# A change to a kernel

A Trainium2 kernel in raw Bass. Each change is traced through the code before it is run; then its result is given, and at the end why.

## The inputs

From the reference program:

~~~python
kernel_name = 'mk_xattn_ffn_d2_seqx_r8_9e6200'
~~~

The reference program's inputs, by name, type and shape:

~~~text
x: float32 [16, 256, 128]
ctx_512: float32 [16, 64, 64]
L0_xattn_Wk: float32 [128, 128]
L0_xattn_bk: float32 [128]
L0_xattn_Wq: float32 [128, 128]
L0_xattn_bq: float32 [128]
L0_xattn_Wv: float32 [128, 128]
L0_xattn_bv: float32 [128]
L0_xattn_Wck: float32 [64, 128]
L0_xattn_bck: float32 [128]
L0_xattn_Wcq: float32 [128, 128]
L0_xattn_bcq: float32 [128]
L0_xattn_Wcv: float32 [64, 128]
L0_xattn_bcv: float32 [128]
L0_xattn_Wp: float32 [128, 128]
L0_xattn_bp: float32 [128]
L0_ffn_w1_w: float32 [512, 128]
L0_ffn_w1_s: float32 [512]
L0_ffn_w2_w: float32 [512, 128]
L0_ffn_w2_s: float32 [512]
L0_ffn_h1_w: float32 [512, 512]
L0_ffn_h1_s: float32 [512]
L0_ffn_h2_w: float32 [512, 512]
L0_ffn_h2_s: float32 [512]
L0_ffn_w3_w: float32 [128, 512]
L0_ffn_w3_s: float32 [128]
L1_xattn_ln1_g: float32 [128]
L1_xattn_ln1_b: float32 [128]
L1_xattn_ln2_g: float32 [128]
L1_xattn_ln2_b: float32 [128]
L1_xattn_a1_wq: float32 [16, 128, 32]
L1_xattn_a1_wk: float32 [16, 128, 32]
L1_xattn_a1_wv: float32 [16, 128, 32]
L1_xattn_a1_li1_w: float32 [512, 128]
L1_xattn_a1_li1_b: float32 [128]
L1_xattn_a1_lnx_g: float32 [128]
L1_xattn_a1_lnx_b: float32 [128]
L1_xattn_a1_lny_g: float32 [128]
L1_xattn_a1_lny_b: float32 [128]
L1_xattn_a1_ln3_g: float32 [128]
L1_xattn_a1_ln3_b: float32 [128]
L1_xattn_a1_li2_w: float32 [128, 512]
L1_xattn_a1_li2_b: float32 [512]
L1_xattn_a1_li3_w: float32 [512, 128]
L1_xattn_a1_li3_b: float32 [128]
L1_xattn_a2_wq: float32 [16, 128, 32]
L1_xattn_a2_wk: float32 [16, 64, 32]
L1_xattn_a2_wv: float32 [16, 64, 32]
L1_xattn_a2_li1_w: float32 [512, 128]
L1_xattn_a2_li1_b: float32 [128]
L1_xattn_a2_lnx_g: float32 [128]
L1_xattn_a2_lnx_b: float32 [128]
L1_xattn_a2_lny_g: float32 [64]
L1_xattn_a2_lny_b: float32 [64]
L1_xattn_a2_ln3_g: float32 [128]
L1_xattn_a2_ln3_b: float32 [128]
L1_xattn_a2_li2_w: float32 [128, 512]
L1_xattn_a2_li2_b: float32 [512]
L1_xattn_a2_li3_w: float32 [512, 128]
L1_xattn_a2_li3_b: float32 [128]
L1_ffn_gate_w: float32 [8, 128]
L1_ffn_gate_b: float32 [8]
L1_ffn_w1: float32 [8, 128, 512]
L1_ffn_b1: float32 [8, 512]
L1_ffn_w2: float32 [8, 512, 128]
L1_ffn_b2: float32 [8, 128]
~~~

## The kernel

This version passes the check below. Parts that the changes do not touch are left out, as marked.

~~~python
from collections import namedtuple
from contextlib import ExitStack, contextmanager
import numpy as np
import concourse.bass as bass
from concourse import mybir
from concourse.alu_op_type import AluOpType as ALU
F32 = mybir.dt.float32
F16 = mybir.dt.float16
BF16 = mybir.dt.bfloat16
U32 = mybir.dt.uint32
I32 = mybir.dt.int32
ACT = mybir.ActivationFunctionType
X = mybir.AxisListType.X
P = 128
B, T, C, CC, TC = 16, 256, 128, 64, 64
TILES = B * T // P
H = 16
HID = 512
# ... lines 19 to 31 left out
    def sb(self, name, shape, dt=F32, ctx=None):
        return (ctx or self.ctx).enter_context(self.nc.sbuf_tensor(name, shape, dt))
# ... lines 34 to 42 left out
        before = self.nc.snapshot_sems()
# ... lines 44 to 58 left out
    for _ in range(products):
# ... lines 60 to 63 left out
    pr.ident = pr.sb("ident", [P, P])
    pr.ident16 = pr.sb("ident16", [P, P], F16)
    pr.identb = pr.sb("identb", [P, P], BF16)
    pr.hide_later = pr.sb("hide_later", [P, 4, P], BF16)
    pr.pow_half = pr.sb("pow_half", [P, 8])
    pr.pow_one = pr.sb("pow_one", [P, 8])
    pr.ones = pr.sb("ones", [P, P])
# ... lines 71 to 84 left out
    pr.first = pr.sb("first", [P, 8])
# ... lines 86 to 91 left out
    def __init__(self, pr, name, tiles, mem, twice=False, add=False, old=None):
        self.nc, self.tiles, self.twice, self.add = pr.nc, tiles, twice, add
# ... lines 94 to 105 left out
    def vector_stats(self, n, src, rows=P):
        v, tiles = self.nc.vector, self.tiles
# ... lines 108 to 119 left out
    def gpsimd_rstd(self, n, rows=P):
        g = self.nc.gpsimd
        mv, tmp, r = self.mv[0:rows], self.tmp[0:rows], self.rstd[0:rows, :]
        half, minus = self.pow_half[0:rows, 0:self.tiles], self.pow_one[0:rows, 0:self.tiles]
        if self.add:
            g.wait_ge(self.aggr_done, n + 1)
            g.tensor_scalar(tmp[:, 0, :], mv[:, :, 1], EPS, None, ALU.add).then_inc(self.var_ready, 1)
        g.wait_ge(self.var_ready, n + 1)
        if not self.twice:
            g.tensor_tensor(r, tmp[:, 0, :], half, ALU.pow).then_inc(self.rstd_ready, 1)
            return
        g.tensor_tensor(tmp[:, 1, :], tmp[:, 0, :], minus, ALU.pow)
        g.tensor_tensor(r, tmp[:, 0, :], half, ALU.pow).then_inc(self.pow_done, 1)
        g.wait_ge(self.pow_done, 4 * n + 1)
        g.tensor_tensor(tmp[:, 2, :], mv[:, :, 1], tmp[:, 1, :], ALU.mult).then_inc(self.pow_done, 1)
        g.wait_ge(self.pow_done, 4 * n + 2)
        g.tensor_scalar(tmp[:, 2, :], tmp[:, 2, :], EPS, None, ALU.add).then_inc(self.pow_done, 1)
        g.wait_ge(self.pow_done, 4 * n + 3)
        g.tensor_tensor(tmp[:, 1, :], tmp[:, 2, :], half, ALU.pow).then_inc(self.pow_done, 1)
        g.wait_ge(self.pow_done, 4 * n + 4)
        g.tensor_tensor(r, r, tmp[:, 1, :], ALU.mult).then_inc(self.rstd_ready, 1)
    def vector_normalise(self, n, out, src, rows=P):
# ... lines 142 to 149 left out
        self.pr, self.mem, self.tag, self.tiles, self.loads = pr, mem, tag, {}, []
# ... lines 151 to 154 left out
    def start(self, engine=None):
        for to, source in self.loads:
# ... lines 157 to 173 left out
    def slot(self, use):
        return self.place[use] % self.size
# ... lines 176 to 180 left out
def l0_attention(pr, mem, ffn, meanwhile):
    nc, io, psum = pr.nc, pr.io, pr.psum
    D, G, W = 8, 4, 32
    NM = 3 * D
    HIDE = 30000.0
    SCALE = 1.0 / float(np.sqrt(D))
    U, M, NV = 10, 8, 5
# ... lines 188 to 195 left out
    res = pr.sb("a_res", [P, 2, C], F32, mem)
# ... lines 197 to 215 left out
    zT = [pr.sb(f"a_zT{i}", [P, T], F32, mem) for i in range(2)]
# ... lines 217 to 221 left out
    QT = [pr.sb(f"a_QT{i}", [P, 2, G, T], F16, mem) for i in range(3)]
    KT = [pr.sb(f"a_KT{i}", [P, G, T], F16, mem) for i in range(3)]
    KcT = [pr.sb(f"a_KcT{i}", [P, G, TC], F16, mem) for i in range(3)]
    V = [pr.sb(f"a_V{i}", [P, 2, H, W], F32, mem) for i in range(3)]
    Vc = [pr.sb(f"a_Vc{i}", [P, 2, 4, 2, W // 2], F32, mem) for i in range(3)]
    nm = pr.sb("a_nm", [P, 2, 4, 2, G], F16, mem)
    nmT = pr.sb("a_nmT", [W, T], F16, mem)
    prob = [pr.sb(f"a_prob{i}", [P, 2, 512], F32, mem) for i in range(5)]
# ... lines 230 to 237 left out
    z_ready, ctx_ready, high, khigh, low = (pr.sem("a_" + x) for x in ("z", "ctx", "high", "khigh", "low"))
    pro_full, pro_a, pro_v = (pr.sem("a_pro_" + x) for x in ("full", "a", "v"))
    max_full, max_done, nm_placed = pr.sem("a_max_full"), pr.sem("a_max"), pr.sem("a_nm_placed")
    st_full, exp_done, sel_done, av_done, ys_ready = (
        pr.sem("a_" + x) for x in ("st_full", "exp", "sel", "av", "ys"))
    den_ready, y_scaled, y_summed, x_done = (pr.sem("a_" + x) for x in ("den_ready", "y_scaled", "y_summed", "x_done"))
    SLOT = {"z": -28, "q0": -20, "q1": -16, "v": -14, "k": -15, "qk0": -24, "kc": -13, "ck": -23, "cv": -13,
            "qk1": -22, "nm": -3, "e0": 12, "e1": 13, "e2": 13, "e3": 18, "e4": 20}
    MAXIMA = {m: m - (12 if m < 5 else 11) for m in range(M)}
    FIRST, LAST = -4, B + 1
# ... lines 248 to 254 left out
    ring = Ring(2)
# ... lines 256 to 263 left out
    rows = lambda j: slice(W * j, W * j + W)
# ... lines 265 to 271 left out
        engine, count = ring.drain[use]
# ... lines 273 to 278 left out
        bank = bank_of(use)
# ... lines 280 to 285 left out
        elif kind in ("qk0", "qk1"):
# ... lines 287 to 292 left out
        elif kind in ("ck", "cv"):
# ... lines 294 to 300 left out
        elif kind in ("q0", "q1"):
# ... lines 302 to 360 left out
        first = score_bank(n, u)
# ... lines 362 to 391 left out
        kind, e, pair = maxima[m]
# ... lines 393 to 400 left out
        first = max_bank(n, m)
# ... lines 402 to 463 left out
        for use in projections(n, u):
# ... lines 465 to 501 left out
        kind, e, pair = maxima[m]
# ... lines 503 to 519 left out
    def vector_projection(use):
        kind, n = use
        bank = bank_of(use)
# ... lines 523 to 539 left out
        elif kind == "cv":
            for a in range(2):
                half = slice(TC * a, TC * a + TC)
                heads = lambda m: m[half, :].rearrange("p (j i a d) -> p i a j d", j=4, a=2, d=D)
# ... lines 544 to 549 left out
    def vector_epilogue(n, k, bank):
        flat = lambda m: m[:, :, :, :].rearrange("p t h d -> p (t h d)")
        if k < 2:
            heads = bank.rearrange("p (h w) -> p h w", w=W)
# ... lines 554 to 557 left out
        elif k == 2:
            heads = bank.rearrange("p (t w) -> p t w", w=W // 2)
# ... lines 560 to 576 left out
        for use in projections(n, u):
# ... lines 578 to 588 left out
        bank = bank_of(use)
# ... lines 590 to 593 left out
        elif kind in ("q0", "q1"):
# ... lines 595 to 617 left out
    def scalar_scores(n, u):
        unit = U * n + u
# ... lines 620 to 623 left out
        first = score_bank(n, u)
        nc.scalar.activation(prob[unit % 5][:, :, 0:width], psum[:, first:first + 2, 0:width], ACT.Exp,
                             scale=SCALE).then_inc(exp_done, 1)
    def scalar_values(n, use):
        nc.scalar.wait_ge(av_done, NV * n + (2, 4, 5)[use])
        if use == 0 and n >= 2:
            nc.scalar.wait_ge(pro_full, ring.full(("e2", n - 2)))
        nc.scalar.activation(ysT[n % 2][:, use, :], psum[:, 4 + use % 2, :], ACT.Copy).then_inc(ys_ready, 1)
# ... lines 632 to 635 left out
        for use, batch in batches(n, u, {0: 9, 1: 11, 2: 12}):
# ... lines 637 to 639 left out
        for use in projections(n, u):
# ... lines 641 to 666 left out
        unit = U * n + u
# ... lines 668 to 675 left out
        for _, batch in batches(n, u, {0: -34}):
            ln.gpsimd_rstd(batch)
        for _, batch in batches(n, u, {0: -30}):
# ... lines 679 to 693 left out
    for slot in (tensor_slot, vector_slot, scalar_slot, gpsimd_slot):
# ... lines 695 to 699 left out
class FirstFfn:
# ... lines 701 to 708 left out
        self.parts = {x: [pr.sb(f"f_{x}{half}", shape, F16, mem) for half in "hl"] for x, shape in self.shapes.items()}
        self.z = [pr.sb(f"f_z{i}", [P, 4, C], F32, mem) for i in range(2)]
        self.ln = LayerNorm(pr, "f_ln", 4, mem)
        self.high, self.low, self.z_ready, self.pro_full = (
            pr.sem("f_" + x) for x in ("high", "low", "z", "pro_full"))
# ... lines 714 to 717 left out
        for name, shape in self.shapes.items():
# ... lines 719 to 721 left out
    def gpsimd_split(self, i):
# ... lines 723 to 725 left out
        whole, high, low = (m[...] if k is None else m[:, k, :] for m in (self.w[name], *self.parts[name]))
# ... lines 727 to 737 left out
def l0_ffn(pr, mem, early, before, after, meanwhile):
    nc, psum = pr.nc, pr.psum
    w, parts, z, ln, z_ready, pro_full = early.w, early.parts, early.z, early.ln, early.z_ready, early.pro_full
    w.arrived(nc.scalar), w.arrived(nc.vector)
    nc.tensor.wait_ge(early.low, len(early.pieces))
    def pair(name, shape):
        return [pr.sb(f"f_{name}{x}", shape, F16, mem) for x in "hl"]
    spare = [pr.xo[:, 4 * i:4 * i + 4, :].rearrange("p t c -> p (t c)") for i in range(7)]
    gate, whole, zT, res = spare[0:2], spare[2:4], [], pr.xo[:, 24:28, :]
    for m in spare[4:6]:
        halves = m.bitcast(F16)
# ... lines 749 to 755 left out
    NB = TILES // 4
    SLOTS = 16
    LAST = SLOTS - 2
# ... lines 759 to 761 left out
    after.tokens_done, after.sums_free, after.done = added, y_out, LAST
# ... lines 763 to 772 left out
        ring = (0, 1, 4) if n == NB - 1 else (0, 1, 2, 3)
        return psum[:, ring[u % len(ring)], :]
    def tensor_product(n, u):
        p, bank = n % 2, bank_of(n, u)
# ... lines 777 to 805 left out
        bank = psum[:, 4, :]
# ... lines 807 to 816 left out
        bank = psum[:, 6, :]
# ... lines 818 to 823 left out
        to = slice(t * P, t * P + P)
# ... lines 825 to 848 left out
        bank = bank_of(n, 2 * m + 1)
# ... lines 850 to 910 left out
    def scalar_next(n, u):
        m, bank, out = u % 4, bank_of(n, u), outputs(u, n)
        scale = w[("h1_s", "h2_s")[u // 4 - 2]][:, m:m + 1]
# ... lines 914 to 933 left out
    def gpsimd_program():
        for s in range(before.tail, before.LAST + 1):
            before.gpsimd_slot(s)
        nc.gpsimd.wait_ge(before.av_done, before.values)
# ... lines 938 to 953 left out
    for name, rows in (("wq", C), ("wk", ck), ("wv", ck)):
        w.add(name, [rows, HID], (None, q(f"{pre}_{name}")))
    w.add("li1", [P, K4, C], (None, q(pre + "_li1_w")))
    for name, source, rows in (("gx", "lnx_g", C), ("bx", "lnx_b", C), ("gy", "lny_g", ck), ("by", "lny_b", ck)):
# ... lines 958 to 970 left out
def mha_ffn(pr, mem, tag, w, dst, tiles, old, before, meanwhile, after=None, routing=None):
    nc, psum, src = pr.nc, pr.psum, pr.xo
# ... lines 973 to 975 left out
    zT = [tiles[2], pr.sb(tag + "_zT1", [P, N4], F32, mem)]
    hT = [pr.sb(f"{tag}_hT{i}", [P, K4, N4], F32, mem) for i in range(2)]
    res = pr.sb(tag + "_res", [P, 4, C], F32, mem)
    ln = LayerNorm(pr, tag + "_ln", 4, mem, old=old)
    z_ready, pro_full, zT_ready = (pr.sem(f"{tag}_{x}") for x in ("z", "pro_full", "zT"))
    full, act_done, y_full, y_out, added = (pr.sem(f"{tag}_{x}") for x in ("full", "act", "y_full", "y_out", "added"))
    if routing:
        added, routing.before = routing.added, before
    NB, SLOTS = TILES // 4, 4
    LAST = NB + 2 if routing else NB
# ... lines 986 to 988 left out
        after.tokens_done, after.banks_free, after.banks_free_at, after.done = added, act_done, 4 * NB, -2
# ... lines 990 to 995 left out
    def tensor_program():
        for n in range(-1, LAST + 1):
            for slot in range(SLOTS):
# ... lines 999 to 1028 left out
                if slot == 3 and routed(n - 2):
                    routing.tensor_turn(n - 2)
    def tensor_closing(n, t):
        bank, to = psum[:, 4, :], slice(t * P, t * P + P)
        if t == 0:
            nc.tensor.wait_ge(act_done, 4 * (n + 1))
            if n:
# ... lines 1036 to 1041 stand in the diff
        if t == 3:
            inst.then_inc(y_full, 1)
    def vector_closing(n):
# ... lines 1045 to 1049 left out
        nc.vector.tensor_tensor(res[:, :, :], psum[:, 4, :].rearrange("p (t c) -> p t c", t=4),
                                w["b3"][:, :].unsqueeze(1).to_broadcast([P, 4, C]), ALU.add).then_inc(y_out, 1)
# ... lines 1052 to 1054 left out
        else:
            nc.vector.tensor_tensor(tokens, tokens, res[:, :, :], ALU.add).then_inc(added, 1)
# ... lines 1057 to 1066 left out
        for slot in slots:
# ... lines 1068 to 1071 left out
    def vector_program():
# ... lines 1073 to 1076 left out
        for n in range(LAST + 1):
            if n == 0:
                nc.vector.wait_ge(before.av_done, before.values)
# ... lines 1080 to 1103 left out
    def scalar_hidden(n, m):
# ... lines 1105 to 1107 left out
        nc.scalar.activation(hT[n % 2][:, m, :], psum[:, (4 * n + m) % 3, :], ACT.Gelu,
                             bias=w["b2"][:, m:m + 1]).then_inc(act_done, 1)
    def scalar_program():
        for n in range(-1, LAST + 1):
            for slot in range(SLOTS):
                if 0 <= n < NB:
                    scalar_hidden(n, slot)
                if 0 <= n + 1 < NB and slot == PRO:
# ... lines 1116 to 1118 left out
                    nc.scalar.activation(zT[(n + 1) % 2][:, :], psum[:, 3, :], ACT.Identity, bias=w["cols"][:, 1, :],
                                         scale=w["cols"][:, 0, :]).then_inc(zT_ready, 1)
# ... lines 1121 to 1126 left out
    def gpsimd_program():
# ... lines 1128 to 1131 left out
        for n in range(LAST + 1):
# ... lines 1133 to 1136 left out
            if n == 0:
                nc.gpsimd.wait_ge(before.av_done, before.values)
# ... lines 1139 to 1166 left out
class SelfAttention:
    U, G, D = 8, 4, 32
    SLOT = {"z": -18, "q0": -16, "k0": -16, "q1": -14, "k1": -14, "v0": -12, "v1": -12, "o": 22, "nm": -2}
    VALUES = {0: 3, 1: 5, 2: 7, 3: 9}
# ... lines 1171 to 1173 left out
    FIRST_MAX, FIRST, LAST = -9, -28, 8 * (B - 1) + 16
# ... lines 1175 to 1179 left out
    SCALE = float(D) ** -0.5
    def __init__(self, pr, mem, tag, w):
        self.pr, self.nc, self.w, self.tag = pr, pr.nc, w, tag
        G, H2 = self.G, range(3)
        sb = lambda name, shape, dt=F32: pr.sb(f"{tag}_{name}", shape, dt, mem)
        self.z = [sb(f"z{i}", [P, 2, C]) for i in range(2)]
        self.zi = sb("zi", [P, 2, C])
        self.zT = [sb("zTx", [P, T]), sb("zTy", [P, T])]
        self.zTh = [sb("zTxh", [P, T], F16), sb("zTyh", [P, T], F16)]
        self.zTl = [sb("zTxl", [P, T], F16), sb("zTyl", [P, T], F16)]
        self.halves = {x: [sb(f"{x}{half}", [P, HID], F16) for half in "hl"] for x in ("wq", "wk", "wv")}
        self.QT = [[sb(f"QT{half}{i}", [P, G, T], F16) for half in "hl"] for i in H2]
        self.KT = [[sb(f"KT{half}{i}", [P, G, T], F16) for half in "hl"] for i in H2]
        self.V = [sb(f"V{i}", [P, 2, HID]) for i in H2]
        self.nm = sb("nm", [P, 2, P], F16)
        self.group_row = sb("group_row", [P, G, P], F16)
        self.group_col = sb("group_col", [P, G, self.D])
        self.group = sb("group", [P, G])
        self.ln_in = LayerNorm(pr, tag + "_lni", 2, mem, twice=True)
        self.ln_x = LayerNorm(pr, tag + "_lnx", 2, mem)
        sem = lambda name: pr.sem(f"{tag}_{name}")
        self.split_high, self.split_low, self.z_there = sem("split_high"), sem("split_low"), sem("z_there")
        self.u_done, self.u_ready, self.z_ready, self.z_low = sem("u_done"), sem("u_ready"), sem("z"), sem("z_low")
        self.pro_full, self.pro_a, self.pro_v, self.high = sem("pro_full"), sem("pro_a"), sem("pro_v"), sem("high")
        self.max_full, self.max_done = sem("max_full"), sem("max")
        self.st_full, self.exp_done, self.sel_done = sem("st_full"), sem("exp"), sem("sel")
        self.sums_done, self.av_done, self.num_out = sem("sums_done"), sem("av"), sem("num")
        self.sums_out = sem("sums_out")
        self.rden_done, self.rb_there, self.oT_ready = sem("rden"), sem("rb"), sem("oT")
# ... lines 1209 to 1224 left out
    def parts(self, s, slots):
        pairs = [(part, *divmod(s - slot, self.U)) for part, slot in slots.items()]
        early = [(part, n) for part in slots if part in self.EARLY for n in (B - 2, B - 1) if s == self.U * n + self.EARLY[part]]
        if "o" in slots and s == self.U * (B - 3) + self.SOONER:
            early.append(("o", B - 3))
        return [(part, batch) for part, batch, rest in pairs
                if rest == 0 and 0 <= batch < B and (batch < B - 2 or part not in self.EARLY)
                and (part, batch) != ("o", B - 3)] + early
# ... lines 1233 to 1240 left out
    def vector_prepare(self):
        v, G, done = self.nc.vector, self.G, self.prepared
# ... lines 1243 to 1250 left out
    def gpsimd_split(self, i):
        g, x = self.nc.gpsimd, ("wq", "wk", "wv")[i]
        high, low = self.halves[x]
# ... lines 1254 to 1264 left out
    def tensor_projection(self, use):
# ... lines 1266 to 1274 left out
        elif kind in "qk":
# ... lines 1276 to 1280 left out
            for i in range(2):
                g = 2 * int(part[1]) + i
                to, cols = bank[:, i * T:i * T + T], slice(g * P, g * P + P)
# ... lines 1284 to 1306 left out
    def tensor_block(self, s):
# ... lines 1308 to 1312 left out
        heads = lambda unit: [(unit // 2, slice(D * (2 * (unit % 2) + i), D * (2 * (unit % 2) + i) + D)) for i in range(2)]
# ... lines 1314 to 1346 left out
    def tensor_sums(self, n, g):
        t, unit, D = self.nc.tensor, self.U * n + 2 * g, self.D
        t.wait_ge(self.exp_done, unit + 2)
        if g == 0 and n:
            if n == B - 1:
                t.wait_ge(self.rden_done, n)
            else:
                t.wait_ge(self.sums_out, n)
        elif g == 0:
            t.wait_ge(self.sums_free, B // 2)
        for kb in range(2):
            for j in range(4):
                inst = t.matmul(self.pr.psum[D * j:D * j + D, 6, 0:T], self.group_col[:, g, :],
                                self.prob[(unit + j // 2) % 4][:, j % 2, kb * T:kb * T + T], start=(g == 0 and kb == 0),
                                stop=(g == self.G - 1 and kb == 1), skip_group_check=True)
        inst.then_inc(self.sums_done, 1)
# ... lines 1363 to 1411 left out
    def vector_low(self, use):
        (kind, k), n = use[0], use[1]
        high, low = (self.QT if kind == "q" else self.KT)[n % 3]
# ... lines 1415 to 1455 left out
    def scalar_projection(self, use):
# ... lines 1457 to 1474 left out
        else:
            if n:
                a.wait_ge(self.xo_done, n)
            a.activation(self.res[:, :, :].rearrange("p t c -> p (t c)"), bank[:, 0:T], ACT.Copy).then_inc(self.pro_a, 1)
    def scalar_scores(self, unit):
        a = self.nc.scalar
        a.wait_ge(self.st_full, unit + 1)
        if unit >= 4:
            a.wait_ge(self.av_done, (unit - 4) // 2 + 1)
        first = self.score_bank(unit)
        a.activation(self.prob[unit % 4][:, :, :], self.pr.psum[:, first:first + 2, :], ACT.Exp,
                     scale=self.SCALE).then_inc(self.exp_done, 1)
    def scalar_values(self, n, half):
        a = self.nc.scalar
        a.wait_ge(self.av_done, self.G * n + 2 * half + 2)
        if n >= 2:
            a.wait_ge(self.oT_ready, n - 1)
        a.activation(self.num[n % 2][:, 2 * half:2 * half + 2, :].rearrange("p g t -> p (g t)"), self.pr.psum[:, 4, :],
                     ACT.Copy).then_inc(self.num_out, 1)
    def scalar_sums(self, n):
        a = self.nc.scalar
        a.wait_ge(self.sums_done, self.G * (n + 1))
        if n:
            a.wait_ge(self.rden_done, n)
        a.activation(self.sums[:, :], self.pr.psum[:, 6, 0:T], ACT.Copy).then_inc(self.sums_out, 1)
# ... lines 1500 to 1509 left out
    def gpsimd_select(self, unit):
        g = self.nc.gpsimd
        g.wait_ge(self.exp_done, unit + 1)
        if unit >= 4:
            g.wait_ge(self.av_done, (unit - 4) // 2 + 1)
# ... lines 1515 to 1556 left out
    def sync_program(self):
        y = self.nc.sync
        for n in range(B):
            y.wait_ge(self.rden_done, n + 1)
            if n:
                y.wait_ge(self.oT_ready, n)
            for g in range(self.G):
                y.dma_start(self.rb[:, g, :], self.rden[g:P:4, :].unsqueeze(1).to_broadcast([P // 4, 4, T])).then_inc(
                    self.rb_there, 16)
    def run(self):
        for s in range(self.done + 1, self.tail):
            self.tensor_slot(s)
        for s in range(self.done + 1, self.tail_vector):
            self.vector_slot(s)
        for s in range(self.done + 1, self.tail):
            self.scalar_slot(s)
        for s in range(self.done + 1, self.tail_gpsimd):
            if s == 32:
                self.pr.clear_old()
            self.gpsimd_slot(s)
# ... lines 1577 to 1585 stand in the diff
    units, values = 2 * B, 2 * B
    OUTS = 2
    SCALE = float(D) ** -0.5
    def __init__(self, pr, mem, tag, w, tiles):
# ... lines 1590 to 1612 stand in the diff
        sem = lambda name: pr.sem(f"{tag}_{name}")
        self.split_high, self.split_low, self.prepared = sem("split_high"), sem("split_low"), sem("prepared")
        self.u_done, self.u_ready, self.z_ready, self.z_low = sem("u_done"), sem("u_ready"), sem("z"), sem("z_low")
        self.pro_full, self.pro_a, self.pro_v, self.high = sem("pro_full"), sem("pro_a"), sem("pro_v"), sem("high")
        self.max_full, self.max_done = sem("max_full"), sem("max")
        self.st_full, self.exp_done, self.av_done, self.num_out = sem("st_full"), sem("exp"), sem("av"), sem("num")
        self.rden_done, self.rb_there, self.oT_ready = sem("rden"), sem("rb"), sem("oT")
        self.xo_done, self.more_done, self.x_done = sem("xo_done"), sem("more_done"), sem("x_done")
        self.ring, self.highs = Ring(2), {}
        for s in range(self.FIRST, self.LAST + 1):
            for use in self.parts(s, self.SLOT):
                self.ring.add(use, "v" if use[0][0] in "qk" else "a")
                if use[0][0] in "qk":
                    self.highs[use] = len(self.highs) + 1
    def parts(self, s, slots):
        pairs = [(part, *divmod(s - slot, self.U)) for part, slot in slots.items()]
        return [(part, batch) for part, batch, rest in pairs if rest == 0 and 0 <= batch < B]
    def bank_of(self, use):
        return self.pr.psum[:, (5, 7)[self.ring.slot(use)], :]
    def tokens(self, m, n):
# ... lines 1633 to 1660 stand in the diff
            self.nc.tensor.wait_ge(self.pro_a, count)
        else:
            self.nc.tensor.wait_ge(self.pro_v, count)
    def tensor_projection(self, use):
        t, (part, n) = self.nc.tensor, use
        bank = self.bank_of(use)
        zT, cT = self.zT, self.cT
        if self.ring.before(use):
            self.tensor_drained(self.ring.before(use))
        if part == "z":
# ... lines 1671 to 1673 left out
            inst = t.transpose(bank[0:CC, T:T + P], self.zc[n % 2][:, 0, :], self.pr.ident[:, :])
        elif part == "k":
            (wh, wl) = self.halves["wk"]
# ... lines 1677 to 1682 stand in the diff
                t.matmul(to, wh[:, cols], cT[1][:, 0:TC], start=(g == 0), stop=False, skip_group_check=True)
                t.matmul(to, wl[:, cols], cT[1][:, 0:TC], start=False, stop=False, skip_group_check=True)
                inst = t.matmul(to, wh[:, cols], cT[2][:, 0:TC], start=False, stop=True, skip_group_check=True)
        elif part[0] == "q":
            (wh, wl) = self.halves["wq"]
            for i in range(2):
                g = 2 * int(part[1]) + i
                to, cols = bank[:, i * T:i * T + T], slice(g * P, g * P + P)
# ... lines 1691 to 1693 left out
        elif part == "v":
            for (x, y) in ((1, 0), (1, 1), (2, 0)):
                for a in range(2):
                    half = slice(TC * a, TC * a + TC)
# ... lines 1698 to 1711 left out
    def tensor_max(self, n):
# ... lines 1713 to 1716 left out
        else:
            t.wait_ge(self.banks_free, self.banks_free_at)
        for g in range(G):
# ... lines 1720 to 1731 stand in the diff
        if e == 0:
            t.wait_ge(self.max_done, 2 * (n + 1))
        to = lambda i, j: self.pr.psum[TC * (j % 2):TC * (j % 2) + TC, 2 * e + j // 2, i * T:i * T + T]
        for i in range(2):
            for (x, y) in ((0, 0), (0, 1), (1, 0)):
                for j in range(4):
                    q = slice(D * j, D * j + D)
                    t.matmul(to(i, j), self.KT[n % 2][x][q, 2 * e + i, :], self.QT[n % 2][y][q, 2 * e + i, :],
                             start=(i + x + y == 0), stop=False, skip_group_check=True)
        if e == 0:
            self.tensor_drained(("nm", n))
        for i in range(2):
            for j in range(4):
                q = slice(D * j, D * j + D)
                inst = t.matmul(to(i, j), self.group_row[q, 2 * e + i, :], self.nmT[n % 2][q, :], start=False, stop=True,
# ... lines 1747 to 1776 stand in the diff
        for use in self.parts(s, self.SLOT):
            self.tensor_projection(use)
    def vector_normed(self, n, k):
        v, un, ctx = self.nc.vector, self.tokens(self.pr.u, n), self.pr.ctx2[:, n:n + 1, :]
        if k == 0:
            if self.FIRST + self.U * n <= self.done:
                v.wait_ge(self.tokens_done, n // 2 + 1)
            self.ln_in.vector_stats(n, un)
        elif k == 1:
            if n:
                v.wait_ge(self.u_ready, n)
            self.ln_in.vector_normalise(n, self.zi, un).then_inc(self.u_done, 1)
# ... lines 1789 to 1800 left out
    def vector_max(self, n):
        v = self.nc.vector
        v.wait_ge(self.max_full, n + 1)
        if n:
            v.wait_ge(self.pro_full, self.ring.full(("nm", n - 1)))
# ... lines 1806 to 1809 left out
    def vector_low(self, use):
# ... lines 1811 to 1816 left out
        self.nc.vector.wait_ge(self.high, self.highs[use])
        self.nc.vector.tensor_tensor(low, bank, high, ALU.subtract).then_inc(self.pro_v, 1)
    def output(self, v, n):
        out = self.tokens(self.pr.xo, n)
        v.wait_ge(self.pro_a, self.ring.drain[("o", n)][1])
        v.tensor_tensor(out, self.res[:, :, :], self.row2("li1_b"), ALU.add).then_inc(self.xo_done, 1)
        v.wait_ge(self.xo_done, 2 * n + 1)
        v.tensor_tensor(out, out, self.tokens(self.pr.u, n), ALU.add).then_inc(self.xo_done, 1)
    def vector_rden(self, n):
# ... lines 1826 to 1854 stand in the diff
        a.wait_ge(self.pro_full, self.ring.full(use))
        if part == "z":
# ... lines 1857 to 1865 stand in the diff
        elif part[0] == "q":
            k = int(part[1])
# ... lines 1868 to 1878 stand in the diff
            if n:
                a.wait_ge(self.xo_done, 2 * n - 1)
            a.activation(self.res[:, :, :].rearrange("p t c -> p (t c)"), bank[:, 0:T], ACT.Copy).then_inc(self.pro_a, 1)
    def scalar_scores(self, n, e):
# ... lines 1883 to 1889 stand in the diff
        a = self.nc.scalar
# ... lines 1891 to 1905 stand in the diff
        g.tensor_tensor(zi, zi, self.row2("g"), ALU.mult).then_inc(self.u_done, 1)
        g.wait_ge(self.u_done, 2 * n + 2)
        g.tensor_tensor(self.tokens(self.pr.u, n), zi, self.row2("b"), ALU.add).then_inc(self.u_ready, 1)
    def gpsimd_low(self, n):
        g = self.nc.gpsimd
# ... lines 1911 to 1918 stand in the diff
        if n < B - 1:
            self.output(g, n)
        g.wait_ge(self.xo_done, 2 * n + 2)
        if n:
            g.wait_ge(self.x_done, n)
        g.tensor_tensor(self.more[:, :, :], self.tokens(self.pr.u, n), self.tokens(self.pr.xo, n), ALU.add).then_inc(self.more_done, 1)
# ... lines 1925 to 1941 stand in the diff
        for n in range(B):
            y.wait_ge(self.rden_done, n + 1)
# ... lines 1944 to 1951 stand in the diff
        for s in range(self.done + 1, self.tail_vector):
            self.vector_slot(s)
        for s in range(self.done + 1, self.tail):
            self.scalar_slot(s)
        for s in range(self.done + 1, self.tail_gpsimd):
# ... lines 1957 to 1977 left out
class Gate:
# ... lines 1979 to 1987 left out
    def gpsimd_halves(self):
# ... lines 1989 to 1991 left out
        g.tensor_copy(self.high[:, :], self.b[:, :]).then_inc(self.split, 1)
        g.wait_ge(self.cleared, 1)
        g.wait_ge(self.split, 1)
        g.tensor_copy(self.rows[0:1, :], self.high[0:1, :]).then_inc(self.ready, 1)
        g.tensor_tensor(self.rows[32:33, :], self.b[32:33, :], self.high[32:33, :], ALU.subtract).then_inc(self.ready, 1)
        g.wait_ge(self.ready, 2)
class Routing:
    def __init__(self, pr, mem, dst, gate):
# ... lines 2000 to 2002 left out
        io, sb, sem = pr.io, lambda name, shape, dt=F32: pr.sb("m_" + name, shape, dt, mem), lambda x: pr.sem("m_" + x)
# ... lines 2004 to 2044 left out
    def sync_second(self, n):
# ... lines 2046 to 2049 left out
        bias = self.by_expert("b2", n).partition_broadcast(P).rearrange("q e c -> q (e c)")
# ... lines 2051 to 2172 left out
def experts(pr, mem, r):
# ... lines 2174 to 2225 left out
    def tensor_hidden(n, m):
# ... lines 2227 to 2232 left out
        cols = slice(m * P, m * P + P)
# ... lines 2234 to 2271 left out
    def vector_turn(n):
        high, low = xTh[n % 2], xTl[n % 2]
# ... lines 2274 to 2327 left out
    def scalar_turn(n):
        high = xTh[n % 2]
# ... lines 2330 to 2334 left out
    def scalar_program():
        scalar_turn(0)
        for n in range(E):
            for m in range(K4):
                b = 2 + 2 * (m % 2)
                nc.scalar.wait_ge(h_full, 4 * n + m + 1)
                nc.scalar.activation(hT[n % 2][:, m, :].rearrange("p (a f) -> p a f", a=2), psum[:, b:b + 2, 0:HALF],
                                     ACT.Relu, bias=b1[n % 3][:, m:m + 1]).then_inc(h_out, 1)
# ... lines 2343 to 2367 left out
def program(nc, io, out, per):
    with ExitStack() as ctx:
# ... lines 2370 to 2379 left out
        def others(f, b):
# ... lines 2381 to 2384 left out
            for a in range(2):
                nc.sync.dma_start(pr.ctx2[TC * a:TC * a + TC, :, :], io["ctx"]).then_inc(pr.ctx2_in, 16)
# ... lines 2387 to 2389 left out
        with pr.phase() as b_outer:
# ... lines 2391 to 2405 left out
            with ExitStack() as c_outer:
# ... lines 2407 to 2419 left out
                routing = Routing(pr, c_outer, out, gate)
# ... lines 2421 to 2427 left out
def by_chunk(v):
    return np.ascontiguousarray(v.reshape(-1, P, *v.shape[1:]).swapaxes(0, 1))
def ffn_layout(k, v):
    if k.endswith("_w"):
        v = by_chunk(v.T)
        return np.ascontiguousarray(v[:, 0]) if v.shape[1] == 1 else v
    return v if k.endswith("w3_s") else by_chunk(v)
def layout(inputs):
    a = {k: np.ascontiguousarray(v) for k, v in inputs.items()}
    for k, v in list(a.items()):
        if k.startswith("L0_ffn_"):
            a[k] = ffn_layout(k, v)
        elif k[-3:] in ("_wq", "_wk", "_wv"):
# ... lines 2441 to 2446 stand in the diff
        v = a["L1_ffn_" + k].reshape(E, -1, P if k == "b1" else C)
        a["L1_ffn_" + k] = np.ascontiguousarray(
            v if k == "b2" else v.transpose(0, 2, 1) if k == "b1" else
            v.reshape(E, K4, P, C).transpose(0, 2, 1, 3).reshape(E, P, K4 * C))
# ... lines 2451 to 2467 left out
~~~

## The check

Each version is built for the chip and then run in the instruction-level simulator with its race detector on. The run must end, and the outputs must be finite and agree with the reference within bounds. A version can fail by a data race, a semaphore race, a deadlock, NaN or inf, wrong values, a read of memory that it has not written, or a refusal by the build. The simulator fills memory that was never written with NaN and refuses most reads of bytes that still belong to an earlier tile.

## Change 1, to the kernel above

~~~diff
--- before.py
+++ after.py
@@ -1036,6 +1036,8 @@
                 nc.tensor.wait_ge(y_out, n)
             else:
                 nc.tensor.wait_ge(before.num_out, 2 * B)
+                if routing:
+                    nc.tensor.wait_ge(before.rden_done, B)
         for k in range(K4):
             inst = nc.tensor.matmul(bank[:, to], hT[n % 2][:, k, to], li3[:, k, :], start=(t == 0 and k == 0),
                                     stop=True, skip_group_check=True)
@@ -1577,9 +1579,11 @@
         self.sync_program()
 class CrossAttention:
     U, G, D = 8, 4, 32
-    SLOT = {"z": -11, "k": -8, "q0": -7, "q1": -6, "v": -4, "nm": -1, "o": 14}
-    SCORES, VALUES, MAXIMA = {0: 0, 1: 2}, {0: 3, 1: 5}, -4
-    FIRST, LAST = -23, 8 * (B - 1) + 17
+    SLOT = {"v": -7, "z": -13, "o": 13, "nm": -2, "k": -10, "q0": -9, "q1": -9}
+    COPIED = {**SLOT, "v": -6}
+    SCORES, VALUES, MAXIMA, FIRST_MAXIMA = {0: 0, 1: 1}, {0: 2, 1: 4}, -5, -4
+    BANKS = (4, 6)
+    FIRST, LAST = -25, 8 * (B - 1) + 17
     tail, steps, tail_vector, tail_gpsimd = 8 * B - 2, 8 * B - 1, 8 * B - 11, 8 * B - 9
     NORMS = {8 * B - 11: [(0, 0)], 8 * B - 9: [(0, 1)], 8 * B - 8: [(1, 0)], 8 * B - 4: [(1, 1)]}
     RSTDS = {8 * B - 9: [0], 8 * B - 7: [1]}
@@ -1590,23 +1594,22 @@
         self.pr, self.nc, self.w, self.tag = pr, pr.nc, w, tag
         G, H2 = self.G, range(2)
         sb = lambda name, shape, dt=F32: pr.sb(f"{tag}_{name}", shape, dt, mem)
-        self.rden, self.res, self.more = sb("rden", [P, T]), sb("res", [P, 2, C]), sb("more", [P, 2, C])
+        self.rden, self.res, self.more = sb("rden", [P, P]), sb("res", [P, 2, C]), sb("more", [P, 2, C])
         self.z = [sb(f"z{i}", [P, 2, C]) for i in H2]
         self.zc = [sb(f"zc{i}", [P, 1, CC]) for i in H2]
         self.zi = sb("zi", [P, 2, C])
-        self.zT, self.cT = ([sb(f"{x}T{k}", [rows, cols], F32 if k == "w" else F16) for k in "whl"]
-                            for x, rows, cols in (("z", P, T), ("c", CC, P)))
-        self.halves = {x: [sb(f"{x}{half}", [rows, HID], F16) for half in "hl"]
-                       for x, rows in (("wq", P), ("wk", CC), ("wv", CC))}
+        self.zT, self.cT = ([sb(f"{x}T{k}", [P, cols], F32 if k == "w" else F16) for k in "whl"]
+                            for x, cols in (("z", T), ("c", P)))
+        self.halves = {x: [sb(f"{x}{half}", [P, HID], F16) for half in "hl"] for x in ("wq", "wk", "wv")}
         self.QT = [[sb(f"QT{half}{i}", [P, G, T], F16) for half in "hl"] for i in H2]
         self.KT = [[sb(f"KT{half}{i}", [P, G, TC], F16) for half in "hl"] for i in H2]
-        self.V = [sb(f"V{i}", [P, H // 2, 2, self.D]) for i in H2]
+        self.V = [sb(f"V{i}", [P, H // 2, self.D]) for i in H2]
         self.nm = sb("nm", [P, 2, P], F16)
         self.nmT = [sb(f"nmT{i}", [P, T], F16) for i in H2]
         self.prob = [sb(f"prob{i}", [P, 2, 2 * T]) for i in range(3)]
         *self.num, self.rb, self.oT = tiles
         self.group_row = sb("group_row", [P, G, TC], F16)
-        self.group_col = sb("group_col", [P, G, 2, self.D])
+        self.chosen = sb("chosen", [P, 2, 2, self.D])
         self.group = sb("group", [P, G])
         self.ln_in, self.ln_x, self.ln_c = (LayerNorm(pr, f"{tag}_ln{x}", tiles, mem, add=True)
                                             for x, tiles in (("i", 2), ("x", 2), ("c", 1)))
@@ -1633,28 +1636,34 @@
         return m[:, 2 * n:2 * n + 2, :]
     def row2(self, name):
         return self.w[name][:, :].unsqueeze(1).to_broadcast([P, 2, C])
+    def maxima_at(self, s):
+        if s == self.FIRST_MAXIMA:
+            return [0]
+        return [n for _, n in self.parts(s, {0: self.MAXIMA}) if n]
     def vector_prepare(self):
-        v, G, done = self.nc.vector, self.G, self.prepared
+        v, G, done, low = self.nc.vector, self.G, self.prepared, slice(CC, P)
         v.memset(self.nm[:, :, :], 0.0)
-        for m in self.V:
-            v.memset(m[...], 0.0)
-        v.memset(self.group_col[...], 0.0).then_inc(done, 1)
+        for m in (*self.cT[1:3], *self.halves["wk"], *self.halves["wv"]):
+            v.memset(m[low, :], 0.0)
+        v.memset(self.chosen[...], 0.0).then_inc(done, 1)
         v.tensor_reduce(self.group[:, :], self.pr.ident[:, :].rearrange("p (j r) -> p r j", r=32)[:, 0:G, :], X,
                         ALU.add).then_inc(done, 1)
         v.wait_ge(done, 2)
-        for g in range(G):
+        for e in range(2):
             for a in range(2):
-                half = self.group_col[TC * a:TC * a + TC, g, a, :].rearrange("p (k r) -> p k r", r=G)
-                v.memset(half[:, :, g], 1.0)
+                for h in range(2):
+                    half = self.chosen[TC * a:TC * a + TC, e, h, :].rearrange("p (k r) -> p k r", r=8)
+                    v.memset(half[:, :, 4 * e + 2 * a + h], 1.0)
         v.tensor_copy(self.group_row[:, :, :], self.group[:, :].unsqueeze(2).to_broadcast([P, G, TC])).then_inc(done, 1)
     def gpsimd_split(self, i):
         g, x = self.nc.gpsimd, ("wq", "wk", "wv")[i]
         high, low = self.halves[x]
         if i == 0:
             self.w.arrived(g)
-        g.tensor_copy(high[:, :], self.w[x][:, :]).then_inc(self.split_high, 1)
+        rows = slice(0, P if x == "wq" else CC)
+        g.tensor_copy(high[rows, :], self.w[x][:, :]).then_inc(self.split_high, 1)
         g.wait_ge(self.split_high, i + 1)
-        g.tensor_tensor(low[:, :], self.w[x][:, :], high[:, :], ALU.subtract).then_inc(self.split_low, 1)
+        g.tensor_tensor(low[rows, :], self.w[x][:, :], high[rows, :], ALU.subtract).then_inc(self.split_low, 1)
     def tensor_drained(self, use):
         engine, count = self.ring.drain[use]
         if engine == "a":
@@ -1677,6 +1686,7 @@
             self.tensor_drained(("z", n))
             if n == 0:
                 t.wait_ge(self.split_low, 3)
+                t.wait_ge(self.prepared, 3)
             t.wait_ge(self.z_low, n + 1)
             for g in range(self.G):
                 to, cols = bank[:, g * TC:g * TC + TC], slice(g * P, g * P + P)
@@ -1720,12 +1730,10 @@
             if g % 2 == 0:
                 self.tensor_drained((f"q{g // 2}", n))
             for i in range(2):
-                for (x, y) in ((0, 0), (0, 1), (1, 0)):
-                    for j in range(4):
-                        q, to = slice(D * j, D * j + D), (i * G + g) * TC
-                        inst = t.matmul(self.pr.psum[:, j, to:to + TC], self.QT[n % 2][x][q, g, i * P:i * P + P],
-                                        self.KT[n % 2][y][q, g, :], start=(g + i + x + y == 0), stop=(x == 1),
-                                        skip_group_check=True)
+                for j in range(4):
+                    q, to = slice(D * j, D * j + D), (i * G + g) * TC
+                    inst = t.matmul(self.pr.psum[:, j, to:to + TC], self.QT[n % 2][0][q, g, i * P:i * P + P],
+                                    self.KT[n % 2][0][q, g, :], start=(g + i == 0), stop=True, skip_group_check=True)
         inst.then_inc(self.max_full, 1)
     def tensor_scores(self, n, e):
         t, D = self.nc.tensor, self.D
@@ -1747,30 +1755,37 @@
                                 skip_group_check=True)
         inst.then_inc(self.st_full, 1)
     def tensor_values(self, n, e):
-        t, unit, psum = self.nc.tensor, 2 * n + e, self.pr.psum
+        t, unit, psum, D = self.nc.tensor, 2 * n + e, self.pr.psum, self.D
         prob = self.prob[unit % 3]
         t.wait_ge(self.exp_done, unit + 1)
-        if e == 0 and n:
-            t.wait_ge(self.rden_done, n)
-        for i in range(2):
-            for pair in range(2):
-                g = 2 * e + i
-                t.matmul(psum[TC * pair:TC * pair + TC, 6, 0:T], self.group_col[:, g, :, :].rearrange("p a d -> p (a d)"),
-                         prob[:, pair, i * T:i * T + T], start=(g == 0), stop=(g == self.G - 1), skip_group_check=True)
         if e == 0:
             self.tensor_drained(("v", n))
         if unit:
             t.wait_ge(self.num_out, unit)
-        for i in range(2):
-            for pair in range(2):
-                heads = self.V[n % 2][:, 2 * (2 * e + i) + pair, :, :].rearrange("p a d -> p (a d)")
-                inst = t.matmul(psum[TC * pair:TC * pair + TC, 4, i * T:i * T + T], heads,
-                                prob[:, pair, i * T:i * T + T], start=(i == 0), stop=True, skip_group_check=True)
+        if e == 0 and n:
+            t.wait_ge(self.rden_done, n)
+        for b in range(4):
+            for a in range(2):
+                keys = slice(TC * a, TC * a + TC)
+                inst = t.matmul(psum[D * b:D * b + D, self.BANKS[a], 0:T], self.V[n % 2][keys, 2 * (2 * e + b % 2) + b // 2, :],
+                                prob[keys, b // 2, b % 2 * T:b % 2 * T + T], start=True, stop=True, skip_group_check=True)
+        if e == 1:
+            inst = self.tensor_sums(n)
         inst.then_inc(self.av_done, 1)
+    def tensor_sums(self, n):
+        for e in range(2):
+            prob = self.prob[(2 * n + e) % 3]
+            for h in range(2):
+                for b in range(4):
+                    first = b % 2 * T + h * P
+                    inst = self.nc.tensor.matmul(self.pr.psum[self.D * b:self.D * b + self.D, self.BANKS[0], T:T + P],
+                                                 self.chosen[:, e, h, :], prob[:, b // 2, first:first + P], start=False,
+                                                 stop=(e + h == 2), skip_group_check=True)
+        return inst
     def tensor_slot(self, s):
         for e, n in self.parts(s, self.SCORES):
             self.tensor_scores(n, e)
-        for _, n in self.parts(s, {0: self.MAXIMA}):
+        for n in self.maxima_at(s):
             self.tensor_max(n)
         for e, n in self.parts(s, self.VALUES):
             self.tensor_values(n, e)
@@ -1826,29 +1841,29 @@
         v = self.nc.vector
         v.wait_ge(self.av_done, 2 * (n + 1))
         if n:
-            v.wait_ge(self.rb_there, 64 * n)
-        v.reciprocal(self.rden[:, :], self.pr.psum[:, 6, 0:T]).then_inc(self.rden_done, 1)
+            v.wait_ge(self.rb_there, 128 * n)
+        v.reciprocal(self.rden[:, :], self.pr.psum[:, self.BANKS[0], T:T + P]).then_inc(self.rden_done, 1)
     def vector_scaled(self, n):
         v = self.nc.vector
-        v.wait_ge(self.rb_there, 64 * (n + 1))
+        v.wait_ge(self.rb_there, 128 * (n + 1))
         v.wait_ge(self.num_out, 2 * (n + 1))
         if n:
             v.wait_ge(self.pro_full, self.ring.full(("o", n - 1)))
         v.tensor_tensor(self.oT[:, :, :], self.num[n % 2][:, :, :], self.rb[:, :, :], ALU.mult).then_inc(self.oT_ready, 1)
     def vector_slot(self, s):
-        for _, n in self.parts(s, {0: self.MAXIMA}):
+        for n in self.maxima_at(s):
             self.vector_max(n)
         for use in self.parts(s, self.SLOT):
             if use[0][0] in "qk":
                 self.vector_low(use)
-        for _, n in self.parts(s, {0: 6}):
+        for _, n in self.parts(s, {0: 5}):
             self.vector_rden(n)
-        for _, n in self.parts(s, {0: 11}):
+        for _, n in self.parts(s, {0: 9}):
             self.vector_scaled(n)
         if s == self.U * (B - 1) + 15:
             self.nc.vector.wait_ge(self.x_done, B - 1)
             self.output(self.nc.vector, B - 1)
-        for k, n in self.parts(s, {4: -13, 0: -23, 1: -21, 2: -18, 3: -16}):
+        for k, n in self.parts(s, {4: -18, 0: -25, 1: -23, 2: -20, 3: -20}):
             self.vector_normed(n, k)
     def scalar_projection(self, use):
         a, (part, n), bank = self.nc.scalar, use, self.bank_of(use)
@@ -1857,9 +1872,10 @@
             if n:
                 a.wait_ge(self.z_low, n)
                 a.wait_ge(self.pro_full, self.ring.full(("v", n - 1)))
-            for tiles, taken, gain, offset in ((self.cT, bank[0:CC, T:T + P], "gy", "by"), (self.zT, bank[:, 0:T], "gx", "bx")):
+            for tiles, rows, cols, gain, offset in ((self.cT, CC, slice(T, T + P), "gy", "by"), (self.zT, P, slice(0, T), "gx", "bx")):
                 for to in tiles[0:2]:
-                    inst = a.activation(to[:, :], taken, ACT.Identity, bias=self.w[offset][:, :], scale=self.w[gain][:, :])
+                    inst = a.activation(to[0:rows, :], bank[0:rows, cols], ACT.Identity, bias=self.w[offset][:, :],
+                                        scale=self.w[gain][:, :])
             inst.then_inc(self.pro_a, 1)
         elif part == "k":
             a.activation(self.KT[n % 2][0][:, :, :].rearrange("p g t -> p (g t)"), bank[:, 0:T], ACT.Copy).then_inc(self.high, 1)
@@ -1868,11 +1884,7 @@
             a.activation(self.QT[n % 2][0][:, 2 * k:2 * k + 2, :].rearrange("p g t -> p (g t)"), bank,
                          ACT.Copy).then_inc(self.high, 1)
         elif part == "v":
-            for b in range(2):
-                half = slice(TC * b, TC * b + TC)
-                inst = a.activation(self.V[n % 2][half, :, b, :], bank[half, 0:T].rearrange("p (i d) -> p i d", d=self.D),
-                                    ACT.Copy)
-            inst.then_inc(self.pro_a, 1)
+            a.activation(self.V[n % 2][:, :, :].rearrange("p i d -> p (i d)"), bank[:, 0:T], ACT.Copy).then_inc(self.pro_a, 1)
         elif part == "nm":
             a.activation(self.nmT[n % 2][:, :], bank.bitcast(F16)[:, 0:T], ACT.Copy).then_inc(self.pro_a, 1)
         else:
@@ -1883,7 +1895,7 @@
         a, unit = self.nc.scalar, 2 * n + e
         a.wait_ge(self.st_full, unit + 1)
         if unit >= 3:
-            a.wait_ge(self.av_done, unit - 2)
+            a.wait_ge(self.av_done, 2 * (n - 1 + e))
         a.activation(self.prob[unit % 3][:, :, :], self.pr.psum[:, 2 * e:2 * e + 2, :], ACT.Exp,
                      scale=self.SCALE).then_inc(self.exp_done, 1)
     def scalar_values(self, n, e):
@@ -1891,15 +1903,15 @@
         a.wait_ge(self.av_done, 2 * n + e + 1)
         if n >= 2:
             a.wait_ge(self.oT_ready, n - 1)
-        a.activation(self.num[n % 2][:, 2 * e:2 * e + 2, :].rearrange("p g t -> p (g t)"), self.pr.psum[:, 4, :],
+        a.activation(self.num[n % 2][:, 2 * e:2 * e + 2, :], self.pr.psum[:, self.BANKS[0]:self.BANKS[1] + 1:2, 0:T],
                      ACT.Copy).then_inc(self.num_out, 1)
     def scalar_slot(self, s):
         for e, n in self.parts(s, self.SCORES):
             self.scalar_scores(n, e)
-        for use in self.parts(s, self.SLOT):
+        for e, n in self.parts(s, self.VALUES):
+            self.scalar_values(n, e)
+        for use in self.parts(s, self.COPIED):
             self.scalar_projection(use)
-        for e, n in self.parts(s, {0: 3, 1: 5}):
-            self.scalar_values(n, e)
     def gpsimd_unnormed(self, n):
         g, zi = self.nc.gpsimd, self.zi[:, :, :]
         g.wait_ge(self.u_done, 2 * n + 1)
@@ -1911,8 +1923,8 @@
         g.wait_ge(self.pro_a, self.ring.drain[("z", n)][1])
         if n:
             g.wait_ge(self.pro_full, self.ring.full(("v", n - 1)))
-        for whole, high, low in (self.cT, self.zT):
-            inst = g.tensor_tensor(low[:, :], whole[:, :], high[:, :], ALU.subtract)
+        for (whole, high, low), rows in ((self.cT, slice(0, CC)), (self.zT, slice(0, P))):
+            inst = g.tensor_tensor(low[rows, :], whole[rows, :], high[rows, :], ALU.subtract)
         inst.then_inc(self.z_low, 1)
     def gpsimd_output(self, n):
         g, x = self.nc.gpsimd, self.tokens(self.pr.x, n)
@@ -1925,17 +1937,16 @@
         g.wait_ge(self.more_done, n + 1)
         g.tensor_tensor(x, x, self.more[:, :, :], ALU.add).then_inc(self.x_done, 1)
     def gpsimd_slot(self, s):
-        for _, n in self.parts(s, {0: -11}):
+        for _, n in self.parts(s, {0: -13}):
             self.gpsimd_low(n)
+        for _, n in self.parts(s, {0: -24}):
+            self.ln_in.gpsimd_rstd(n)
         for _, n in self.parts(s, {0: -22}):
-            self.ln_in.gpsimd_rstd(n)
-        for _, n in self.parts(s, {0: -20}):
             self.gpsimd_unnormed(n)
-        for _, n in self.parts(s, {0: -17}):
+        for _, n in self.parts(s, {0: -19}):
             self.ln_c.gpsimd_rstd(n)
-        for _, n in self.parts(s, {0: -15}):
             self.ln_x.gpsimd_rstd(n)
-        for _, n in self.parts(s, {0: 16}):
+        for _, n in self.parts(s, {0: 15}):
             self.gpsimd_output(n)
     def sync_program(self):
         y = self.nc.sync
@@ -1944,8 +1955,9 @@
             if n:
                 y.wait_ge(self.oT_ready, n)
             for g in range(self.G):
-                y.dma_start(self.rb[:, g, :], self.rden[g:P:4, :].unsqueeze(1).to_broadcast([P // 4, 4, T])).then_inc(
-                    self.rb_there, 16)
+                for h in range(2):
+                    y.dma_start(self.rb[:, g, h * P:h * P + P],
+                                self.rden[2 * g + h:P:8, :].unsqueeze(1).to_broadcast([P // 8, 8, P])).then_inc(self.rb_there, 16)
     def run(self):
         for s in range(self.done + 1, self.tail):
             self.tensor_slot(s)
@@ -2441,6 +2453,9 @@
             a[k] = np.ascontiguousarray(v.transpose(1, 0, 2).reshape(v.shape[1], -1))
         elif k.startswith("L0_xattn_") and k[-1] in "qk":
             a[k] = np.ascontiguousarray(v.reshape(*v.shape[:-1], 4, 4, -1).swapaxes(-3, -2).reshape(v.shape))
+        elif k == "L1_xattn_a2_li1_w":
+            heads = [(2 * e + b % 2) * 4 + 2 * (b // 2) + i for e in range(2) for i in range(2) for b in range(4)]
+            a[k] = by_chunk(v.reshape(H, -1, C)[heads].reshape(v.shape))
         elif k.endswith(("li1_w", "li3_w", "li2_b")):
             a[k] = by_chunk(v)
     for k in ("w2", "b1", "b2"):
~~~

### Trace

1. Diff hunks in order.
- `tensor_closing`: adds a wait on `before.rden_done` >= B when `routing`.
- Slot tables: `SLOT`, `COPIED`, `SCORES`, `VALUES`, `MAXIMA`, `FIRST_MAXIMA`, `BANKS`, `FIRST`.
- Buffers: `rden` [P,P]; `cT`/`halves` on 128 rows; `V` [P,8,32]; `chosen` replaces `group_col`.
- `vector_prepare`, `gpsimd_split`: zero rows 64:128, split rows 0:64.
- `k` projection: waits `prepared` >= 3.
- `tensor_max`: high parts only.
- `tensor_values`/`tensor_sums`: banks 4 and 6, sums in bank 4 columns 256:384.
- `vector_rden`, `vector_scaled`: bank 4, 128 per batch.
- Scalar copies, the `prob` guard, `scalar_values` over two banks.
- `gpsimd` slots, `sync` DMAs, `li1_w` layout.

2. Space. `V` falls by 1 KiB twice, `rden` by 512 B, `chosen` is 512 B against 1024 B. `cT` and `halves` gain partitions, not bytes per partition. The total shrinks.

3. Zero rows. Are `cT[1:3]`, `halves["wk"]` and `halves["wv"]` rows 64:128 written before the K=128 reads? `v.memset(m[low, :], 0.0)` precedes the `chosen` memset, whose increment is the first of three. VectorE is strict FIFO, and the third increment (`group_row` copy) also follows the `memset(..., 1.0)` loop. PE waits `prepared` >= 3 at the first `k`, ahead of `v` and the sums on the same queue. Rows 0:64 come from the split (`split_low` >= 3), the ScalarE copy and `gpsimd_low`. `bias=self.w[offset]` has 64 rows for "by", matching `to[0:rows]`. Where `vector_prepare` is called is left out.

4. Heads. Scores put head j of group g=2e+i at rows 64·(j%2), pair j//2, columns i·T. Values use a=j%2, b//2=pair, b%2=i, with V index 2g+pair, and write rows 32b of bank (4,6)[a], copied to `num[:, 2e+a]`. So chunk 2e+a, rows 32b hold head 4(2e+b%2)+2(b//2)+a. The layout list enumerates e, i, b with exactly that expression. For e=0, a=1, b=2: head 0·4+2+1=3; list entry (0,1,2) is 3. The permutation agrees.

5. Sums and written bits. Values use `start=True` on banks 4 and 6 per 32-row quadrant; the Trainium skill's PSUM page says this clears bits over the whole bank in those quadrants. At e=1 all eight value matmuls come first, so columns 256:384 of bank 4 have clear bits; the sum for e=h=0 overwrites and three more add. Row 32b+8k+(4e+2a+h) receives keys of half a, query half h. `rden[2g+h:P:8]` with g=2e+a takes 16 such rows and repeats each 8 times into `rb[:, g, h*P:...]`. For row 45 (b=1, k=1), g=2, h=1, the source is 40+5=45, correct. The two row tiles a=0 and a=1 go to different banks, so no row-tile collision arises; the sums use all rows.

6. `prob` reuse. Three slots. Unit 2n needs unit 2(n-2)+1 read: `av_done` 2(n-1), the value given. Unit 2n+1 overwrites unit 2(n-1), now also read by the sums of n-1, whose completion is `av_done` 2n: given 2(n-1+1)=2n. Unit 3 waits 2; unit 31 waits 30. No stale overwrite.

7. Banks 4 and 6 against PE. `values` waits `num_out` >= unit, and e=0 waits `rden_done` >= n, so both readers finish first. At n=0 is the preceding FFN's VectorE read of bank 4 over? PE slot 1 runs `v(1)`, whose ring predecessor two back is `q0(1)`; it waits on `vector_low` at vector slot -1, issued after the FFN's vector work since `after.done` is -2. Values start at slot 2. After the last batch, the new `rden_done` wait covers bank 4 and `num_out` 2B covers both banks; `num_out` gains 2 per batch.

8. Ring order. Per period: v(n+1)@8n+1, z(n+2)@8n+3, o(n-1)@8n+5, nm(n+1) then k(n+2)@8n+6, q0,q1@8n+7. ScalarE takes v at 8n+2, still between q1 and z, so `pro_a` counts keep their order. `nm` waits on z, `k` on o, `q1` on k, all served in earlier or equal slots. Scores (n,1)@8n+1 wait for values (n-1,1)@8n-4. `maxima_at(-4)` gives [0], -5 gives none, 3 gives [1]. q(0)@-9 and nm(0)@-2 surround it. No cycle appears.

9. WAR on single buffers. `zT`/`cT` for n+2 are written after v(n+1) by `pro_full`; readers k, q, v of n+1 lie before. `KT[n%2]` is rewritten by k(n+2)@8n+6 after scores@8n+1, ordered by PE program order and `pro_full`.

10. Normalisation slots. k=2 and k=3 now share slot -20 with both rstd at -19. Even if k=3 needs `ln_c`, GpSimd reaches that rstd needing only `aggr_done` from k=2. Unnormed@-22 precedes. `FIRST`=-25 equals the first stats; n<=2 take the `tokens_done` wait, as with -23. Lines 1789 to 1800 are left out.

11. DMA counts: 4·2·16=128 per batch, matching `128 * n` and `128 * (n + 1)`. The next batch is gated by `oT_ready`.

12. Maxima from high parts only: the same `nmT` is added to every score of a row group and cancels in the softmax, so a slightly off maximum is harmless. `start=(g + i == 0)` clears each bank j once; the rest overwrite on clear bits.

13. Bank 4 readers. `scalar_values(n,1)` and `vector_rden(n)` both start at `av_done` 2n+2, ScalarE on columns 0:256 and VectorE on 256:384 of bank 4. Nothing orders them. The same skill page says read against read collides on the chip. Both are reads of disjoint bytes, so no data dependency exists; the printed lines do not show whether the check counts such a pair. This stays open as the one risk.

14. `psum[:, 4:7:2, 0:T]` selects banks 4 and 6 as [128,2,256], equal to the `num` slice; bank 5 is untouched.

15. Weighing: layout, bits, buffer guards, counts and slots agree. The riskiest new access is bank 4 shared by values and sums, with writers closed by `t.wait_ge(self.rden_done, n)` and the added closing wait. The unordered read pair is a possible bank conflict, short of a memory race. A pass is the forecast.

Verdict before the run: it passes the check (chance of passing: 69 in 100).

### Result

The version failed with a data race.

~~~text
PsumBankConflict: PSUM bank conflict (core 0): DVE READ(psum) and the earlier Activation READ(psum) both use PSUM bank 4, partitions 0-31, and nothing orders them: the earlier instruction is Activation instruction #1008 and engine DVE is only synchronized with Activation instructions through #1002.
Prior Instruction I-24105 : ACT Activation wait:S[c_av]>=2 out=[dt.float32@f_h1_wh_set+512:[[1024, 128], [1, 512]]] in=[dt.float32@psum_set+2048:[[4096, 128], [1024, 2], [1, 256]], 0, 1, 0] func=ActivationFunctionType.Copy  update:S[c_num]++1
Current Instruction I-23556 : DVE Reciprocal wait:S[c_av]>=2 out=[dt.float32@c_rden_set:[[128, 128], [1, 128]]] in=[dt.float32@psum_set+2304:[[4096, 128], [1, 128]]]  update:S[c_rden]++1
~~~

## Trying a fix

Step 13 found it: ScalarE's copy update c_num reads bank 4 from byte 2048, the Reciprocal from 2304, both behind c_av >= 2. `vector_rden` must also wait `num_out` >= 2(n+1). Waiting there keeps both readers and the shared bank; the later direction is closed through PE's `rden_done` wait.

~~~diff
--- before.py
+++ after.py
@@ -1843,4 +1843,5 @@
         if n:
             v.wait_ge(self.rb_there, 128 * n)
+        v.wait_ge(self.num_out, 2 * (n + 1))
         v.reciprocal(self.rden[:, :], self.pr.psum[:, self.BANKS[0], T:T + P]).then_inc(self.rden_done, 1)
     def vector_scaled(self, n):
~~~

`num_out` gains two per batch, so the wait holds the reciprocal until the copy for e=1 has finished. That copy is in ScalarE slot 8n+4, the reciprocal in VectorE slot 8n+5; its `oT_ready` wait needs only batch n-2, scaled at 8n-7. No cycle appears. The next copy of bank 4 follows PE's `rden_done` wait. The remaining risk is a fault the early stop hid, at a phase boundary or in left-out lines. Chance of passing: 82 in 100.

The patched version passed the check.

The run confirms that ordering the two readers clears the conflict, with no second fault shown; the patched version was not run on a chip. It cures the fault and keeps the whole change. The overlap of the reciprocal with the batch's second copy is given up. The try's "from byte 2048" is wrong: 2048 and 2304 count float32 elements, so they are bytes 8192 and 9216. No further printed place needs mending.

## Why change 1 failed

The rule that decides is one of banks, not bytes. By the Trainium skill's PSUM page, two engines that access one bank and quadrant at the same time collide, reads against reads and disjoint columns included, and it measured the error and wrong data on trn2. Before the change the reciprocal read bank 6 and the copy bank 4, so separate banks protected the pair without any wait between them. A chip is likely harmed, since one increment releases both; not run there.

The trace in hindsight. Step 13 found the exact pair and wrote "Nothing orders them". It then left it open: "the printed lines do not show whether the check counts such a pair". The PSUM page that the step itself cited counts read against read as a collision. "Both are reads of disjoint bytes, so no data dependency exists" applied a byte rule where a bank rule decides.

Step 15 repeats this as "short of a memory race" and ranks an unordered pair, present in every batch, below a pass. Step 7 checked bank 4 for PE against its readers, not for reader against reader within a batch.

The recounts in steps 2, 5, 6, 8 and 11 hold: for example row 45 comes from 40+5, unit 31 waits 30, and 4·2·16 is 128. The patched version passed with that layout, those guards and those counts unchanged.

To carry over. When a change puts two results into one PSUM bank, check that the ScalarE and VectorE readers that share a 32-partition quadrant of that bank are ordered with each other, even on disjoint columns; a shared wait on the producer does not order them.
